# A change to a kernel

A Trainium2 kernel in Tile. Each change is traced through the code before it is run; then its result is given, and at the end why.

## The inputs

The reference program's inputs, by name, type and shape:

~~~text
x: float32 [4, 256, 256]
ctx_512: float32 [4, 64, 64]
g_xattn: float32 [4]
g_ffn: float32 [4]
L0_xattn_Wq: float32 [2048, 256]
L0_xattn_w_kc_q: float32 [16, 128, 192]
L0_xattn_w_kc_kv: float32 [16, 128, 64]
L0_xattn_W_qr: float32 [16, 192, 64]
L0_xattn_W_kr: float32 [16, 64, 64]
L0_xattn_Wo: float32 [256, 2048]
L0_ffn_gate_w: float32 [16, 256]
L0_ffn_gate_b: float32 [16]
L0_ffn_w1: float32 [16, 176, 256]
L0_ffn_b1: float32 [16, 176]
L0_ffn_w2: float32 [16, 256, 176]
L0_ffn_b2: float32 [16, 256]
L0_ffn_w3: float32 [16, 176, 256]
L0_ffn_b3: float32 [16, 176]
L0_ffn_ws1: float32 [352, 256]
L0_ffn_bs1: float32 [352]
L0_ffn_ws2: float32 [256, 352]
L0_ffn_bs2: float32 [256]
L0_ffn_ws3: float32 [352, 256]
L0_ffn_bs3: float32 [352]
L1_xattn_Wq: float32 [2048, 256]
L1_xattn_w_kc_q: float32 [16, 128, 192]
L1_xattn_w_kc_kv: float32 [16, 128, 64]
L1_xattn_W_qr: float32 [16, 192, 64]
L1_xattn_W_kr: float32 [16, 64, 64]
L1_xattn_Wo: float32 [256, 2048]
L1_ffn_w1: float32 [1024, 256]
L1_ffn_b1: float32 [1024]
L1_ffn_w2: float32 [256, 1024]
L1_ffn_b2: float32 [256]
L2_xattn_Wq: float32 [256, 256]
L2_xattn_Wkv_expand: float32 [512, 64]
L2_xattn_Wout: float32 [256, 256]
L2_ffn_weight: float32 [256, 256]
L2_ffn_bias: float32 [256]
L3_xattn_Wq: float32 [256, 256]
L3_xattn_Wkv_expand: float32 [512, 64]
L3_xattn_Wout: float32 [256, 256]
L3_ffn_gate_w: float32 [256, 8]
L3_ffn_w_gate_up: float32 [8, 256, 1024]
L3_ffn_w_down: float32 [8, 512, 256]
L3_ffn_shared_gate_up: float32 [256, 1024]
L3_ffn_shared_down: float32 [512, 256]
~~~

## The kernel

This version passes the check below. Parts that the changes do not touch are left out, as marked.

~~~python
from contextlib import ExitStack
import numpy as np
import concourse.bass as bass
import concourse.tile as tile
from concourse import mybir
from concourse.masks import make_identity
from concourse._compat import with_exitstack
F32 = mybir.dt.float32
BF16 = mybir.dt.bfloat16
F16 = mybir.dt.float16
I32 = mybir.dt.int32
U32 = mybir.dt.uint32
AF = mybir.ActivationFunctionType
ALU = mybir.AluOpType
AX = mybir.AxisListType
P = 128
B, S, D = 4, 256, 256
T = B * S
NT = T // P
TH = 512
NG = T // TH
TPG = TH // P
L, DC = 64, 64
NH, DK, CQ, CQH, R = 16, 128, 192, 96, 64
NP = NH // 2
NQ = NH // 4
EPS = 1e-5
NEG = -1e30
LOWEST = -3e38
TAKEN = 3e38
ROUND = 12582912.0
# ... lines 32 to 36 left out
def _blocks(experts, keep):
    return (T * keep + experts * (P - 1)) // P
# ... lines 39 to 42 left out
BIG = E3 * W3
X0W = E0 * W0
HALF = 16384
EARLY3 = 4
HIDDEN = EARLY3 * W3
C_SLOTS = 3
FIXED = 2 * DC + 8 + 2 * E0 + E0 + 8 + 2 * E3 + 4 + NB0 + 8 + 2 * NT + 1 + L + 2 + 1
FIXED16 = P + NB0 + P + E0 * E0
@with_exitstack
def tile_flamingo(ctx: ExitStack, tc: tile.TileContext, a: dict, out: bass.AP):
    nc = tc.nc
    const = ctx.enter_context(tc.tile_pool(name="const", bufs=1))
    sb = ctx.enter_context(tc.tile_pool(name="sb", bufs=2))
    dram = ctx.enter_context(tc.tile_pool(name="dram", bufs=1, space=bass.MemoryType.DRAM))
    psum = ctx.enter_context(tc.tile_pool(name="psum", bufs=2, space=bass.MemoryType.PSUM))
    def ps_mm():
        return psum.tile([P, 512], F32, tag="mm", name="mm", bufs=4)
    def ps_wide():
        return psum.tile([P, 2, 512], F32, tag="wide", name="wide", bufs=2)
    def t4(shape, name, dtype=F32):
        return sb.tile(shape, dtype, tag="t4", name=name, bufs=6)
    def region(tag, cols, name):
        return sb.tile([P, cols], F32, tag=tag, name=name, bufs=1)
    class Carver:
        def __init__(self, *regions):
            self.left = list(regions)
# ... lines 69 to 81 left out
    def small(shape, name, bufs=3):
        return sb.tile(shape, F32, tag=name, name=name, bufs=bufs)
    kept: dict = {}
    copies = [0]
    def evacuate(dst, src):
        copies[0] += 1
        if copies[0] % 2:
            nc.scalar.copy(dst, src)
        else:
            nc.vector.tensor_copy(dst, src)
    stream = const.tile([P, NT, D], F32, tag="x", name="x")
    x = [stream[:, t, :] for t in range(NT)]
    big = const.tile([P, BIG], F32, tag="big", name="big")
    def load_x(t, engine):
        engine.dma_start(out=x[t], in_=a["x"][t * P : (t + 1) * P, :])
    for t in range(TPG):
        load_x(t, nc.scalar if t % 2 else nc.sync)
    ident = const.tile([P, P], F32, tag="ident", name="ident")
    make_identity(nc, ident)
    ones = const.tile([P, P], F32, tag="ones", name="ones")
    nc.gpsimd.memset(ones, 1.0)
    eps = const.tile([P, 1], F32, tag="eps", name="eps")
    nc.gpsimd.memset(eps, EPS)
    def output_bias(name, src):
        c = const.tile([P, D], F32, tag="b2", name=name)
        nc.gpsimd.dma_start(out=c[: src.shape[0]], in_=src)
        return c
    fixed = const.tile([P, FIXED], F32, tag="fixed", name="fixed")
    fixed16 = const.tile([P, FIXED16], F16, tag="fixed16", name="fixed16")
    left, left16 = [fixed], [fixed16]
    def take(n, pieces=left):
        cut, pieces[0] = pieces[0][:, :n], pieces[0][:, n:]
        return cut
# ... lines 115 to 130 left out
    before = take(P, left16)
    upto = take(E0 * E0, left16).rearrange("p (e f) -> p e f", e=E0)
    ones16 = const.tile([P, P], F16, tag="ones16", name="ones16")
    causal16 = const.tile([P, L], BF16, tag="causal16", name="causal16")
    ident16 = const.tile([P, P], BF16, tag="ident16", name="ident16")
    bias_0 = const.tile([96, 2 * F0], BF16, tag="bias_0", name="bias_0")
    shared_is = const.tile([96, 2], BF16, tag="shared_is", name="shared_is")
    bd_k = const.tile([P, B, P], F32, tag="bd_k", name="bd_k")
    ctxT = const.tile([DC, B, 2, L], F32, tag="ctxT", name="ctxT")
    tg = const.tile([P, 8], F32, tag="tg", name="tg")
    def whole(src, parts=P):
        def load(w):
            nc.sync.dma_start(out=w[:parts, : src.shape[1]], in_=src)
        return load
    def halves(src, n):
        def load(w):
            nc.sync.dma_start(
                out=w[:, : n * src.shape[1]].rearrange("p (c f) -> p c f", c=n),
                in_=src.rearrange("(c p) f -> p c f", p=P),
            )
        return load
    def head_attention(layer, quant):
        def load(w):
            nc.sync.dma_start(out=w[:, :1024], in_=a[f"L{layer}_q_out"])
            nc.sync.dma_start(out=w[:DC, 1024:1536], in_=a[f"L{layer}_kv"])
            if quant:
                nc.sync.dma_start(
                    out=w[:, 1536:2048].rearrange("p (c d) -> p c d", c=2),
                    in_=a["L2_weight"].rearrange("(c p) d -> p c d", p=P),
                )
        return load
# ... lines 162 to 171 left out
    at = [0, 0]
    def issue(upto=C_SLOTS):
        while at[0] < len(loads) and at[0] - at[1] < upto:
            name, load = loads[at[0]]
            w = sb.tile([P, 2048], F32, tag="C", name=f"w_{name}", bufs=C_SLOTS)
            load(w)
            loaded[name] = w
            at[0] += 1
    def used(name):
        del loaded[name]
        at[1] += 1
        issue()
    def load_experts0(lo, hi):
        w = big[:, lo * W0 : hi * W0].rearrange("p (e n) -> p e n", n=W0)
        for name, parts, at, n in (("w13", P, 0, W0U), ("w2", FC0, W0U, 2 * D)):
            nc.sync.dma_start(
                out=w[:parts, :, at : at + n],
                in_=a[f"L0_{name}"][:, lo * n : hi * n].rearrange("p (e n) -> p e n", n=n),
            )
    def load_experts3(lo, hi, after=None):
        for e in range(lo, hi):
            w = big[:, e * W3 : (e + 1) * W3]
            for name, at, n in (("w_gate_up", 0, 2), ("w_down", 4 * F3, 4)):
# ... lines 195 to 199 left out
                if after is not None:
                    tc.add_manual_dep(
# ... lines 202 to 222 left out
    context = sb.tile([P, 512], F32, tag="low", name="context", bufs=1)
    ctx2, kvr = (context[:, i * B * DC : (i + 1) * B * DC].rearrange("p (b d) -> p b d", b=B) for i in range(2))
    nc.sync.dma_start(out=ctx2.rearrange("p b d -> p (b d)"), in_=a["ctx"])
    b2_0 = const.tile([P, D], F32, tag="b2", name="b2_0")[:X0]
    nc.sync.dma_start(out=b2_0, in_=a["L0_b2"])
    def prepare():
# ... lines 229 to 244 left out
        ps = ps_mm()
# ... lines 246 to 249 left out
        ps = ps_mm()
# ... lines 251 to 254 left out
        bias_t = sb.tile([P, 512], F32, tag="low", name="bias_t", bufs=1)[:96, : 2 * F0]
# ... lines 256 to 275 left out
    sums0 = [dram.tile([T + P, D], F32, tag=f"sums0{i}", name=f"sums0{i}") for i in range(2)]
    sums3 = [dram.tile([T + P, D], F32, tag="sums3", name="sums3")]
    def zeroed(rows, zeros):
        nc.sync.dma_start(out=rows.rearrange("(p r) d -> p (r d)", p=P), in_=zeros[:, : rows.shape[0] * D // P])
    def tiled(rows, layer):
        order = "(p t) d -> p t d" if layer == 0 else "(t p) d -> p t d"
        return rows[:T].rearrange(order, t=NT)
    def keep_rows(sums, layer):
        for t in range(NT):
            nc.sync.dma_start(out=tiled(sums, layer)[:, t, :], in_=x[t])
    def layernorm(g, scalar=False):
        mv = small([P, TPG, 2], "mv")
        for i in range(TPG):
            st = small([P, 6], "st")
            nc.vector.bn_stats(st, x[g * TPG + i])
            nc.vector.bn_aggr(mv[:, i, :], st)
        rstd = small([P, TPG], "rstd")
        nc.scalar.activation(rstd, mv[:, :, 1], AF.Sqrt, bias=eps)
        nc.vector.reciprocal(rstd, rstd)
        xn = []
        if scalar:
            shift = small([P, TPG], "shift")
            nc.vector.scalar_tensor_tensor(shift, mv[:, :, 0], -1.0, rstd, ALU.mult, ALU.mult)
        for i in range(TPG):
            n = sb.tile([P, D], F32, tag="xn", name="xn", bufs=6)
            if scalar:
                nc.scalar.activation(n, x[g * TPG + i], AF.Identity, bias=shift[:, i : i + 1], scale=rstd[:, i : i + 1])
                xn.append(n)
                continue
            kept["normal"] = nc.vector.tensor_scalar(
                n, x[g * TPG + i], mv[:, i, 0:1], rstd[:, i : i + 1], ALU.subtract, ALU.mult
            )
            xn.append(n)
        return xn
    def transposed(tiles, dtype=F32):
        xT = sb.tile([P, 2, TH], dtype, tag="xT", name="xT", bufs=2)
        for c in range(2):
            ps = ps_mm()
            for i, n in enumerate(tiles):
                nc.tensor.transpose(ps[:, i * P : (i + 1) * P], n[:, c * P : (c + 1) * P], ident)
            evacuate(xT[:, c, :], ps)
        return xT
    def normalised():
        out = []
        for g in range(NG):
            xn = layernorm(g)
            out.append((transposed(xn), xn))
        return out
    def mm2(ps, w, xT):
        for c in range(2):
            nc.tensor.matmul(ps, w(c), xT[:, c, :], start=(c == 0), stop=(c == 1))
    def exponentials(e, src):
        groups, n = e.shape[1], e.shape[2]
        mx = sb.tile([P, 16], F32, tag="mx", name="mx", bufs=3)[:, :groups]
        nc.vector.tensor_reduce(mx, src, AX.X, ALU.max)
        nc.vector.tensor_tensor(e, src, mx.unsqueeze(2).to_broadcast([P, groups, n]), ALU.subtract)
        nc.scalar.activation(e, e, AF.Exp)
    def weights(e):
        groups, n = e.shape[1], e.shape[2]
        sm = sb.tile([P, 16], F32, tag="sm", name="sm", bufs=3)[:, :groups]
        nc.vector.tensor_reduce(sm, e, AX.X, ALU.add)
        nc.vector.reciprocal(sm, sm)
        nc.gpsimd.tensor_tensor(e, e, sm.unsqueeze(2).to_broadcast([P, groups, n]), ALU.mult)
    def softmax_inplace(e, src):
        exponentials(e, src)
        weights(e)
    def transposed_pairs(e):
        aT = t4([P, NP, P], "attnT")
        ev = e.rearrange("p h l -> p (h l)")
        for half in range(2):
            ps = ps_mm()
            for i in range(4):
                pr = half * 4 + i
                nc.tensor.transpose(ps[:, i * P : (i + 1) * P], ev[:, pr * P : (pr + 1) * P], ident)
            nc.scalar.copy(aT[:, half * 4 : half * 4 + 4, :].rearrange("p i t -> p (i t)"), ps)
        return aT
    def gated_add(t, ps, gate):
        nc.vector.scalar_tensor_tensor(x[t], ps, gate, x[t], ALU.mult, ALU.add)
    def in_flight(scores, attend, gate, beside=iter(())):
        made, outs = {}, {}
        for i in range(NT + 3):
            next(beside, None)
            if i < NT:
                made[i] = scores(i)
            if i >= 3:
                gated_add(i - 3, outs.pop(i - 3)[:, :D], gate)
            if 1 <= i <= NT:
                weights(made[i - 1])
            if 2 <= i < NT + 2:
                outs[i - 2] = attend(i - 2, made.pop(i - 2))
    def in_turn(n, first, second):
        pending = None
        for i in range(n):
            made = first(i)
            if pending is not None:
                second(i - 1, pending)
            pending = made
        second(n - 1, pending)
# ... lines 374 to 376 left out
        rest = wqk[:, 1024:1536].rearrange("p (f s d) -> p f s d", f=NQ, s=2)
        rT = w_rk0[:, : NP * CQ].rearrange("r (h q) -> r h q", h=NP)
        kT = w_rk0[:, NP * CQ :].rearrange("r (h d) -> r h d", h=NP)
        for f2 in range(NQ // 2):
# ... lines 381 to 448 left out
    def fold_output(w_kv, parts):
        wvo = sb.tile([P, NP, D], F32, tag="wvo", name="wvo", bufs=1)
# ... lines 451 to 472 left out
    def at_once(steps):
        while True:
            try:
                next(steps)
            except StopIteration as end:
                return end.value
    def streamed(name, cols, n):
        return [
            lambda i=i: (loaded[f"{name}{i}"][:, :cols], n, lambda: used(f"{name}{i}")) for i in range(2)
        ]
    def latents():
        t = big[:, HALF:].rearrange("p (g r t) -> p g r t", g=NG, r=NP)
        return [t[:, g] for g in range(NG)]
    def latent_attend(qcT, wvo, gate, swapped=False):
        vos: dict = {}
        def values(b):
            v = region(("wqk", "weff")[b % 2], 2048, "vo").rearrange("p (q j o) -> p q j o", q=4, j=2)
            for r in range(2):
# ... lines 491 to 521 left out
        def attend(t, e):
            aT, vo = transposed_pairs(e), vos[t // 2]
            ps = ps_mm()
            for s in range(NP):
                nc.tensor.matmul(ps[:, :D], aT[:, s, :], vo[:, s, :], start=(s == 0), stop=(s == NP - 1))
            return ps
        in_flight(scores, attend, gate)
    def attention0(gate):
# ... lines 530 to 594 left out
        def finished(f, g):
            for up, ps in enumerate(sums.pop((f, g))):
                last.append(nc.scalar.copy(qcT[g][:, 2 * f + up, :], ps))
# ... lines 598 to 622 left out
        tc.add_manual_dep(
# ... lines 624 to 628 left out
        wvo = at_once(output)
        for e in (0, 4, 8):
            load_experts0(e, e + 4)
        latent_attend(qcT, wvo, gate, swapped=True)
# ... lines 633 to 662 left out
        for j, ps in enumerate(pss):
# ... lines 664 to 683 left out
        wvo = yield from fold_output(loaded["L1_kv"][:, : NH * DC], streamed("L1_wo", 2048, NP))
        used("L1_kv")
        return weff, wvo
    def attention1(gate):
        weff, wvo = kept.pop("fold1")
        qcT = latents()
        xT = [transposed(layernorm(0))]
        for g in range(NG):
            for pr in range(NP):
                if g == 0 and pr == NP // 2:
                    xT.append(transposed(layernorm(1)))
                ps = ps_mm()
                mm2(ps, lambda c: weff[:, c, pr * P : (pr + 1) * P], xT[g])
                evacuate(qcT[g][:, pr, :], ps)
        latent_attend(qcT, wvo, gate)
    def keys_values(layer, kbd, vbd):
        kept[layer] = kbd, vbd = (
            kbd.rearrange("p (h b i l) -> p h b i l", h=2, b=B, i=4),
            vbd.rearrange("p (b r j d) -> p b r j d", b=B, r=NP, j=2),
        )
        w_kv = loaded[f"L{layer}"][:DC, 1024:1536]
        nc.gpsimd.memset(vbd, 0.0)
        yield
        for half in range(2):
            ps = ps_mm()
            kT = ps[:, : B * L].rearrange("p (b l) -> p b l", b=B)
            nc.tensor.matmul(kT, w_kv[:, half * P : (half + 1) * P], ctxT[:, :, 0, :], start=True, stop=True)
            if layer == 3:
                for i in range(4):
                    nc.scalar.mul(kbd[:, half, :, i, :], kT, which[:, i : i + 1])
                yield
                continue
            for b in range(B):
                nc.vector.tensor_tensor(
                    kbd[:, half, b],
                    kT[:, b : b + 1, :].to_broadcast([P, 4, L]),
                    which.unsqueeze(2).to_broadcast([P, 4, L]),
                    ALU.mult,
                )
        for b in range(B):
            ps = ps_mm()
            nc.tensor.matmul(
                ps[:, :D], ctxT[:, b].rearrange("d j l -> d (j l)"), w_kv[:, D : 2 * D], start=True, stop=True
            )
            psv = ps[:, :D].rearrange("p (r j d) -> p r j d", r=NP, j=2)
            for j in range(2):
                rows = slice(j * L, (j + 1) * L)
                if layer == 3:
                    nc.scalar.copy(vbd[rows, b, :, j, :], psv[rows, :, j, :])
                else:
                    evacuate(vbd[rows, b, :, j, :], psv[rows, :, j, :])
            yield
    def attention23(layer, gate, beside):
        kbd, vbd = kept.pop(layer)
        w = loaded[f"L{layer}"]
        w_q = w[:, :512].rearrange("p (c o) -> p c o", c=2)
        w_o = w[:, 512:1024].rearrange("p (c o) -> p c o", c=2)
        products, qT = [], []
        for g in range(NG):
            xT = transposed(layernorm(g, layer == 3))
            pss = [ps_mm() for _ in range(2)]
            for half, ps in enumerate(pss):
                mm2(ps, lambda c: w_q[:, c, half * P : (half + 1) * P], xT)
            products.append(pss)
        for pss in products:
            q = sb.tile([P, 2, TH], F32, tag="xT", name="qT", bufs=2)
            for half, ps in enumerate(pss):
                nc.scalar.mul(q[:, half, :], ps, 0.25)
            qT.append(q)
        def scores(t):
            g, i = divmod(t, TPG)
            ps = ps_wide()
            masked = t % 2 == 0
            if masked:
                for a in range(2):
                    nc.tensor.matmul(
                        ps[:, a, :].rearrange("p (h l) -> p h l", l=L),
                        ident16,
                        causal16.unsqueeze(1).to_broadcast([P, 8, L]),
                        start=True,
                        stop=False,
                    )
            for half in range(2):
# ... lines 767 to 776 left out
            src = ps.rearrange("p a (h l) -> p (a h) l", l=L)
            mx = small([P, NH], "mx")
            nc.vector.tensor_reduce(mx, src, AX.X, ALU.max)
            for a in range(2):
                nc.vector.tensor_tensor(
# ... lines 782 to 784 left out
                    .rearrange("p (f i) -> p f i", f=2)
                    .unsqueeze(3)
                    .to_broadcast([P, 2, 4, L]),
                    ALU.subtract,
                )
            nc.scalar.activation(e, e, AF.Exp)
            return e
        def attend(t, e):
# ... lines 793 to 800 left out
                    start=True,
                    stop=True,
                    tile_position=(0, r * 32),
                )
            cT = sb.tile([P, 2 * P], F32, tag="xn", name="ctxTok", bufs=6)
            nc.scalar.copy(cT, ps[:, : 2 * P])
            ps = ps_mm()
            for half in range(2):
                nc.tensor.matmul(
                    ps[:, :D], cT[:, half * P : (half + 1) * P], w_o[:, half, :], start=(half == 0), stop=(half == 1)
                )
            return ps
        in_flight(scores, attend, gate, beside)
        if layer == 3:
            used("L3")
    def keyed(layer, gate):
        beside = iter(())
        if layer == 2:
            values = region("wqk", 2048, "values")
            for _ in keys_values(2, region("weff", 2048, "kbd2"), values[:, :1024]):
                pass
            beside = keys_values(3, region("wvo", 2048, "kbd3"), values[:, 1024:])
        attention23(layer, gate, beside)
        for _ in beside:
            pass
    def chosen(xT, w, n, keep, bias, gate, extra, cut):
        lg = ps_mm()
        for t in range(NT):
            g, i = divmod(t, TPG)
            for c in range(2):
                nc.tensor.matmul(
                    lg[:, t * n : (t + 1) * n], xT[g][:, c, i * P : (i + 1) * P], w[:, c, :], start=(c == 0), stop=(c == 1)
                )
        probs = cut([P, NT, n])
        softmax_inplace(probs, lg[:, : NT * n].rearrange("p (t e) -> p t e", e=n))
        yield
        m = n + 8 - keep
        ranked = cut([P, NT, m])
        nc.vector.memset(ranked[:, :, n:], LOWEST)
        if bias is None:
            nc.vector.tensor_copy(ranked[:, :, :n], probs)
        else:
            nc.vector.tensor_tensor(
                ranked[:, :, :n], probs, bias.unsqueeze(1).to_broadcast([P, NT, n]), ALU.add
            )
        top = cut([P, NT, 8])
        for t in range(NT):
            nc.vector.max(top[:, t, :], ranked[:, t, :n])
        nc.vector.memset(top[:, :, keep:], LOWEST)
        taken = cut([P, NT, m])
        for t in range(NT):
            nc.vector.match_replace(
                out=taken[:, t, :], in_to_replace=top[:, t, :], in_values=ranked[:, t, :], imm_value=TAKEN
            )
        yield
        mask = cut([P, NT, n])
        nc.vector.tensor_tensor(mask, taken[:, :, :n], ranked[:, :, :n], ALU.not_equal)
        cw = sb.tile([P, NT, X0], F32, tag="cw", name="cw", bufs=1)[:, :, : n + extra]
        if extra:
            nc.gpsimd.memset(cw[:, :, n:], 1.0)
        nc.vector.tensor_tensor(cw[:, :, :n], mask, probs, ALU.mult)
        if bias is None:
            total = small([P, NT], "total", 1)
            nc.vector.tensor_reduce(total, top[:, :, :keep], AX.X, ALU.add)
            nc.vector.reciprocal(total, total)
            nc.vector.tensor_tensor(
                cw[:, :, :n], cw[:, :, :n], total.unsqueeze(2).to_broadcast([P, NT, n]), ALU.mult
            )
        gated = cut([P, NT, n])
        nc.vector.tensor_scalar(gated, cw[:, :, :n], gate, None, ALU.mult)
        yield
        return cw, gated, mask
    def placed(mask, n, keep, nb, stride, number, cut, keeping):
        order = [cut([P, NT, 8 + n]) for _ in range(2)]
        for o in order:
            nc.gpsimd.memset(o[:, :, :8], 0.0)
        nc.vector.tensor_copy(order[0][:, :, 8:], mask)
        m16 = cut([P, NT + 1, n], F16)
        nc.vector.memset(m16[:, NT, :], 0.0)
        nc.vector.tensor_copy(m16[:, :NT, :], mask)
        ps = ps_mm()
        pos_ps = ps[:, : (NT + 1) * n].rearrange("p (t e) -> p t e", e=n)
        nc.tensor.matmul(pos_ps, before, m16, start=True, stop=False)
        for j in range(1, NT + 1):
            nc.tensor.matmul(pos_ps[:, j:, :], ones16, m16[:, : NT + 1 - j, :], start=False, stop=(j == NT))
        step, at = 1, 0
        while step < n:
            a_, b_ = order[at], order[1 - at]
            nc.vector.tensor_tensor(b_[:, :, 8:], a_[:, :, 8:], a_[:, :, 8 - step : 8 - step + n], ALU.add)
            step, at = 2 * step, 1 - at
        rank = cut([P, NT, n])
        nc.vector.tensor_tensor(rank, order[at][:, :, 8:], mask, ALU.mult)
        yield
        pos = cut([P, NT + 1, n])
        nc.vector.tensor_copy(pos, pos_ps)
# ... lines 896 to 900 left out
        nc.vector.tensor_tensor(
            per[:, :, :8],
            pos[:, NT, :].unsqueeze(2).to_broadcast([P, n, 8]),
            full.unsqueeze(1).to_broadcast([P, n, 8]),
            ALU.is_gt,
        )
        nc.vector.tensor_reduce(nblocks, per[:, :, :8], AX.X, ALU.add)
        nc.vector.tensor_tensor(
            per, nblocks.unsqueeze(1).to_broadcast([P, n, n]), upto[:, :n, :n], ALU.mult
        )
        nc.vector.tensor_reduce(ends, per, AX.X, ALU.add)
        nc.vector.tensor_tensor(first, ends, nblocks, ALU.subtract)
        place_of = cut([P, NT, n])
        nc.vector.scalar_tensor_tensor(
            place_of, first.unsqueeze(1).to_broadcast([P, NT, n]), float(P), pos[:, :NT, :], ALU.mult, ALU.add
        )
        yield
        dest = cut([P, keep * NT])
        rank2, place2 = (v.rearrange("p t e -> p (t e)") for v in (rank, place_of))
        for k in range(keep):
            nc.vector.scalar_tensor_tensor(own[:, k, :], rank2, float(k + 1), place2, ALU.is_equal, ALU.mult)
        nc.vector.tensor_reduce(dest, own.rearrange("p k (t e) -> p (k t) e", e=n), AX.X, ALU.add)
        blk = cut([P, keep * NT])
        off = cut([P, keep * NT])
        nc.vector.tensor_scalar(blk, dest, (1.0 - P) / 2, 1.0 / P, ALU.add, ALU.mult)
        nc.vector.tensor_scalar(blk, blk, ROUND, None, ALU.add)
        nc.vector.tensor_scalar(blk, blk, ROUND, None, ALU.subtract)
# ... lines 928 to 931 left out
        ps = ps_mm()
# ... lines 933 to 958 left out
        offset = keeping([1, nb], I32)
# ... lines 960 to 971 left out
    def stored(normal, layer, n):
        xd = dram.tile([T, D + n], F32, tag=f"xd{layer}", name=f"xd{layer}")
        for g, xn in enumerate(normal):
            for i, n in enumerate(xn):
                t = g * TPG + i
                nc.sync.dma_start(out=tiled(xd, layer)[:, t, :D], in_=n)
        return xd
    def with_weights(xd, layer, gated):
        nc.sync.dma_start(out=tiled(xd, layer)[:, :, D:], in_=gated)
    class Experts:
        def __init__(self, route, xd, n, nb, stride, width, chunk, sums, w, bias, hTs, between):
            self.gather, self.scatter, self.expert, self.offset, self.used = route
            self.xd, self.experts, self.nb, self.stride = xd, n, nb, stride
            self.width, self.chunk, self.n = width, chunk, width // chunk
            self.sums, self.w, self.bias, self.hTs = sums, w, bias, hTs
            self.between = between
            self.ring = [sb.tile([P, 4, D], F32, tag="xT", name="ring", bufs=2) for _ in range(2)]
            self.weight: dict = {}
            self.xs: dict = {}
            self.at: dict = {}
            self.st: dict = {}
        def fetch(self, b):
            xs = sb.tile([P, D + self.experts], F32, tag="xn", name="xs", bufs=6)
            nc.gpsimd.indirect_dma_start(
                out=xs,
                out_offset=None,
                in_=self.xd,
                in_offset=bass.IndirectOffsetOnAxis(ap=self.gather[:, b : b + 1].bitcast(U32), axis=0),
            )
            self.xs[b] = xs
# ... lines 1002 to 1023 left out
        def up(self, b):
            st, r, n = self.st[b], self.at[b], self.width
            ps = ps_wide()
            s = st[:, D : D + n]
            if self.bias is not None:
                nc.tensor.matmul(
                    ps[:, 0, : 2 * n], self.bias[1][:, b : b + 1].to_broadcast([96, P]), self.bias[0], start=True, stop=False
                )
                for c in range(2):
                    nc.tensor.matmul(
                        ps[:, 0, : 2 * n],
                        st[:, c * P : (c + 1) * P],
                        self.w[:, bass.ds(r + c * 2 * n, 2 * n)],
                        start=False,
                        stop=(c == 1),
                    )
                gate, lin = ps[:, 0, :n], ps[:, 0, n : 2 * n]
            else:
                for c in range(2):
                    for k in range(2):
                        nc.tensor.matmul(
                            ps[:, k, :n],
                            st[:, c * P : (c + 1) * P],
                            self.w[:, bass.ds(r + (2 * c + k) * n, n)],
                            start=(c == 0),
                            stop=(c == 1),
                        )
                gate, lin = ps[:, 0, :n], ps[:, 1, :n]
            nc.scalar.activation(s, gate, AF.Silu)
            nc.vector.scalar_tensor_tensor(s, lin, self.weight.pop(b), s, ALU.mult, ALU.mult)
        def turn_hidden(self, b):
            st, f = self.st[b], self.chunk
            ps = ps_mm()
            for j in range(self.n):
                nc.tensor.transpose(ps[:f, j * P : (j + 1) * P], st[:, D + j * f : D + (j + 1) * f], ident)
            hT = self.hTs(st, b)
            nc.scalar.copy(hT, ps[:f, : self.n * P])
            self.st[b] = st, hT
        def down(self, b):
            (st, hT), r = self.st.pop(b), self.at.pop(b) + 4 * self.width
            ps = ps_mm()
            for j in range(self.n):
                nc.tensor.matmul(
                    ps[:, :D],
                    hT[:, j * P : (j + 1) * P],
                    self.w[: self.chunk, bass.ds(r + j * D, D)],
                    start=(j == 0),
                    stop=(j == self.n - 1),
                )
            y = self.ring[b // 4 % 2][:, b % 4, :]
            if b % 2:
                nc.vector.tensor_copy(y, ps[:, :D])
            else:
                nc.scalar.copy(y, ps[:, :D])
            nc.gpsimd.indirect_dma_start(
                out=self.sums[b % len(self.sums)],
                out_offset=bass.IndirectOffsetOnAxis(ap=self.scatter[:, b : b + 1].bitcast(U32), axis=0),
                in_=y,
                in_offset=None,
                compute_op=ALU.add,
            )
        def run(self, sure):
            self.blocks(0, sure, self.between)
            used = nc.values_load(self.used, min_val=0, max_val=self.nb)
            with tc.If(used > sure):
                self.blocks(sure, self.nb, lambda i: None)
# ... lines 1090 to 1104 left out
    def behind(later, sooner):
        tc.add_manual_dep(
            later.ins,
            sooner.ins.name,
            mybir.DependencyInfo(mybir.DependencyClass.NoSync, mybir.DependencyReason.DATA),
            reason="not sooner",
        )
    def in_three(n, first, second, third):
        for i in range(n + 2):
            for k, f in enumerate((first, second, third)):
                if 0 <= i - k < n:
                    f(i - k)
    def ffn0(gate):
# ... lines 1118 to 1123 left out
        def routing():
            cw, gated, mask = yield from chosen(xT, gate0, E0, K0, gate0_b, gate, 2, cut)
            route.append(cw)
            with_weights(xd, 0, gated)
            route.append((yield from placed(mask, E0, K0, NB0, W0, number0, cut, places)))
# ... lines 1129 to 1133 left out
        def up(t):
            g, i = divmod(t, TPG)
            ps = ps_wide()
            for j in range(2):
                nc.tensor.matmul(
                    ps[:, j, : 2 * F0], shared_is[:, j : j + 1].to_broadcast([96, P]), bias_0, start=True, stop=False
                )
            for c in range(2):
                for j in range(2):
                    nc.tensor.matmul(
                        ps[:, j, : 2 * F0], xT[g][:, c, i * P : (i + 1) * P], s13[:, j, c, :], start=False, stop=(c == 1)
                    )
            st = t4([P, 1024], "shared")
            s = st[:, : 2 * F0].rearrange("p (j f) -> p j f", j=2)
            nc.scalar.activation(s, ps[:, :, :F0], AF.Silu)
            nc.vector.tensor_tensor(s, ps[:, :, F0 : 2 * F0], s, ALU.mult)
            held[t] = st
            next(steps, None)
        def turn(t):
            ps = ps_mm()
            for j in range(4):
                nc.tensor.transpose(ps[:FC0, j * P : (j + 1) * P], held[t][:, j * FC0 : (j + 1) * FC0], ident)
            nc.scalar.copy(held[t][:FC0, 512:], ps[:FC0])
            next(steps, None)
        def down(t):
            hT = held.pop(t)[:FC0, 512:]
            ps = ps_mm()
            for j in range(4):
                nc.tensor.matmul(
                    ps[:, :D], hT[:, j * P : (j + 1) * P], s2[:, j // 2, j % 2, :], start=(j == 0), stop=False
                )
            pt = ps_mm()
            nc.tensor.transpose(pt[:X0, :P], route[0][:, t, :], ident)
            cwT = sb.tile([P, D], F32, tag="xn", name="cwT", bufs=6)[:X0, :P]
            nc.scalar.copy(cwT, pt[:X0, :P])
            nc.tensor.matmul(ps[:, :D], cwT, b2_0, start=False, stop=True)
            gated_add(t, ps[:, :D], gate)
        in_three(NT, up, turn, down)
        for _ in steps:
# ... lines 1173 to 1180 left out
        def hTs(st, b):
            return st[:FC0, 432:688]
# ... lines 1183 to 1185 left out
        def between(i):
            if i % 3 == 2 and not ended:
                try:
                    next(fold)
                except StopIteration as end:
                    ended.append(end.value)
            if i > 32 and ended:
                next(ternary, None)
        moe = Experts(placing, xd, E0, NB0, W0, F0, FC0, sums0, big[:, : E0 * W0], (bias_0, choice), hTs, between)
        moe.run(SURE0)
        kept["fold1"] = ended[0]
        for t in range(NT):
            if t % TPG == 0:
                tiles = slice(t, t + TPG)
                nc.sync.dma_start(out=stream[:, tiles, :], in_=tiled(sums0[0], 0)[:, tiles, :])
                more = t4([P, TPG, D], "more")
                nc.scalar.dma_start(out=more, in_=tiled(sums0[1], 0)[:, tiles, :])
            if t % 2 == 0:
                two, its = slice(t, t + 2), slice(t % TPG, t % TPG + 2)
                done = nc.vector.tensor_tensor(stream[:, two, :], stream[:, two, :], more[:, its, :], ALU.add)
        load_experts3(0, EARLY3, done)
        for _ in ternary:
            pass
    def ffn3(gate):
        normal = normalised()
        xT = [xt for xt, _ in normal]
        xd = stored([xn for _, xn in normal], 3, E3)
        cut = Carver(*(region(tag, 2048, "scratch3") for tag in ("weff", "wqk")))
        route: list = []
        def routing():
            _, gated, mask = yield from chosen(xT, gate3, E3, K3, None, gate, 0, cut)
            with_weights(xd, 3, gated)
            route.append((yield from placed(mask, E3, K3, NB3, W3, number3, cut, cut)))
        steps = routing()
        next(steps)
        gu = loaded["L3_sgu"].rearrange("p (c k n) -> p c k n", c=2, k=2)
        dn = loaded["L3_sd"][:, :1024].rearrange("p (f o) -> p f o", f=4)
        held: dict = {}
        def up(t):
            g, i = divmod(t, TPG)
            ps = ps_wide()
            for c in range(2):
                for k in range(2):
                    nc.tensor.matmul(
                        ps[:, k, :], xT[g][:, c, i * P : (i + 1) * P], gu[:, c, k, :], start=(c == 0), stop=(c == 1)
                    )
            st = t4([P, 1024], "shared")
            s = st[:, :F3]
            nc.scalar.activation(s, ps[:, 0, :], AF.Silu)
            nc.vector.tensor_tensor(s, ps[:, 1, :], s, ALU.mult)
            held[t] = st
            next(steps, None)
        def turn(t):
            ps = ps_mm()
            for j in range(4):
                nc.tensor.transpose(ps[:, j * P : (j + 1) * P], held[t][:, j * P : (j + 1) * P], ident)
            nc.scalar.copy(held[t][:, 512:], ps)
            next(steps, None)
        def down(t):
            hT = held.pop(t)[:, 512:]
            ps = ps_mm()
            for j in range(4):
                nc.tensor.matmul(ps[:, :D], hT[:, j * P : (j + 1) * P], dn[:, j, :], start=(j == 0), stop=(j == 3))
            gated_add(t, ps[:, :D], gate)
        in_three(NT, up, turn, down)
        for _ in steps:
            pass
        used("L3_sgu")
        used("L3_sd")
        keep_rows(sums3[0], 3)
        hidden = region("wvo", 2048, "hidden3")
        def hTs(st, b):
            return hidden[:, (b % 4) * 512 : (b % 4 + 1) * 512]
        moe = Experts(route[0], xd, E3, NB3, W3, F3, P, sums3, big, None, hTs, lambda i: None)
        moe.run(SURE3)
    def ternary(k):
        return loaded[f"L1_w{k}"][:, :1024].bitcast(BF16)
    def three_terms(terms, v, rest):
        nc.scalar.copy(terms[0], v)
        nc.gpsimd.tensor_tensor(rest, v, terms[0], ALU.subtract)
        nc.vector.tensor_copy(terms[1], rest)
        nc.vector.tensor_tensor(terms[2], rest, terms[1], ALU.subtract)
    def ternary1():
        n = D * 1024
        sums = small([P, 2], "sums", 1)
        for k in range(2):
            part = small([P, 16], "part", 2)
            for i in range(4):
                nc.vector.tensor_reduce(
                    part[:, i * 4 : (i + 1) * 4],
                    loaded[f"L1_w{k + 1}"][:, i * 512 : (i + 1) * 512].rearrange("p (a b) -> p a b", a=4),
                    AX.X,
                    ALU.add,
                    apply_absolute_value=True,
                )
                yield
            nc.vector.tensor_reduce(sums[:, k : k + 1], part, AX.X, ALU.add)
        ps = ps_mm()
        nc.tensor.matmul(ps[:, :2], ones, sums, start=True, stop=True)
        thr = small([P, 2], "thr", 1)
        nthr = small([P, 2], "nthr", 1)
        nc.vector.tensor_scalar(thr, ps[:, :2], 1.0 / n, 0.7, ALU.mult, ALU.mult)
        nc.vector.tensor_scalar(nthr, thr, -1.0, None, ALU.mult)
        for k in range(2):
            for i in range(4):
                v = loaded[f"L1_w{k + 1}"][:, i * 512 : (i + 1) * 512]
                low = sb.tile([P, 512], F32, tag="low", name="low", bufs=1)
                nc.vector.tensor_scalar(low, v, nthr[:, k : k + 1], None, ALU.is_le)
                nc.vector.scalar_tensor_tensor(
                    ternary(k + 1)[:, i * 512 : (i + 1) * 512], v, thr[:, k : k + 1], low, ALU.is_ge, ALU.subtract
                )
                yield
    def ffn1(gate):
        b2_1 = output_bias("b2_1", a["L1_b2"].partition_broadcast(P))
        w1 = ternary(1).rearrange("p (c f) -> p c f", c=2)
        w2 = ternary(2).rearrange("p (f o) -> p f o", f=8)
        hidden = big[:, HIDDEN:].bitcast(BF16).rearrange("p (g k f t) -> p g k f t", g=NG, k=3, f=8)
        def inputs(g):
            two = sb.tile([P, 2, 2, TH], BF16, tag="xT", name="xT", bufs=2)
            more = t4([P, 1024], "more")
            third = more[:, :512].bitcast(BF16).rearrange("p (c t) -> p c t", c=2)
            xn = layernorm(g)
            for c in range(2):
                ps = ps_mm()
                for i, n in enumerate(xn):
                    nc.tensor.transpose(ps[:, i * P : (i + 1) * P], n[:, c * P : (c + 1) * P], ident)
                rest = more[:, 512:]
                nc.scalar.copy(two[:, 0, c, :], ps)
                nc.vector.tensor_tensor(rest, ps, two[:, 0, c, :], ALU.subtract)
                nc.scalar.copy(two[:, 1, c, :], rest)
                nc.vector.tensor_tensor(third[:, c, :], rest, two[:, 1, c, :], ALU.subtract)
            return two[:, 0], two[:, 1], third
        xT = [inputs(0)]
        def up(g):
            for f2 in range(4):
                if g == 0 and f2 == 2:
                    xT.append(inputs(1))
                h = t4([P, 2, TH], "h")
                for j in range(2):
                    f = 2 * f2 + j
                    ps = ps_mm()
                    for k, term in enumerate(xT[g]):
                        for c in range(2):
                            nc.tensor.matmul(
                                ps,
                                w1[:, c, f * P : (f + 1) * P],
                                term[:, c, :],
                                start=(k == 0 and c == 0),
                                stop=(k == 2 and c == 1),
                            )
                    nc.scalar.activation(h[:, j, :], ps, AF.Gelu, bias=b1_1[:, f : f + 1])
                three_terms([hidden[:, g, k, 2 * f2 : 2 * f2 + 2, :] for k in range(3)], h, h)
            return hidden[:, g]
        def down(g, terms):
            for i in range(TPG):
                ps = ps_mm()
                for f in range(8):
                    for k in range(3):
                        nc.tensor.matmul(
                            ps[:, :D],
                            terms[:, k, f, i * P : (i + 1) * P],
                            w2[:, f, :],
                            start=(f == 0 and k == 0),
                            stop=(f == 7 and k == 2),
                        )
                y = sb.tile([P, D], F32, tag="xn", name="y", bufs=6)
                nc.vector.tensor_tensor(y, ps[:, :D], b2_1, ALU.add)
                gated_add(g * TPG + i, y, gate)
        in_turn(NG, up, down)
        used("L1_w1")
        used("L1_w2")
        load_experts3(EARLY3, E3)
    def weights2(gate):
        w = loaded["L2"][:, 1536:2048].rearrange("p (c d) -> p c d", c=2)
        ws = small([P, 2], "ws", 1)
        inv = small([P, 2], "wsi", 1)
        largest = nc.vector.tensor_reduce(ws, w, AX.X, ALU.max, apply_absolute_value=True)
        behind(largest, kept["normal"])
        nc.vector.tensor_scalar(ws, ws, 1e-8, 1.0 / 127.0, ALU.max, ALU.mult)
        nc.vector.reciprocal(inv, ws)
        wq = t4([P, 2, D], "wq")
        for c in range(2):
            q = wq[:, c, :]
            nc.vector.tensor_scalar(q, w[:, c, :], inv[:, c : c + 1], ROUND, ALU.mult, ALU.add)
            nc.vector.tensor_scalar(q, q, ROUND, 127.0, ALU.subtract, ALU.min)
            nc.vector.tensor_scalar(q, q, -128.0, ws[:, c : c + 1], ALU.max, ALU.mult)
        nc.vector.tensor_scalar(wq, wq, gate, None, ALU.mult)
        wqT = sb.tile([P, 768], F32, tag="hits", name="wqT", bufs=1)[:, :512].rearrange("p (d o) -> p d o", d=2)
        ps = ps_mm()
        for d in range(2):
            for c in range(2):
                nc.tensor.transpose(
                    ps[:, d * D + c * P : d * D + (c + 1) * P], wq[:, c, d * P : (d + 1) * P], ident
                )
        nc.scalar.copy(wqT.rearrange("p d o -> p (d o)"), ps)
        return wqT
    def ffn2(gate):
        bias_2 = output_bias("bias_2", a["L2_bias"].partition_broadcast(P))
        used("L2")
        wqT = kept.pop("weights2")
        nc.gpsimd.tensor_tensor(bias_2, bias_2, gate.to_broadcast([P, D]), ALU.mult)
        for g in range(NG):
            xn = layernorm(g, True)
            tiles = stream[:, g * TPG : (g + 1) * TPG, :]
            nc.gpsimd.tensor_tensor(tiles, tiles, bias_2.unsqueeze(1).to_broadcast([P, TPG, D]), ALU.add)
            xs = small([P, TPG], "xs")
            xi = small([P, TPG], "xi")
            for i, n in enumerate(xn):
                nc.vector.tensor_reduce(xs[:, i : i + 1], n, AX.X, ALU.max, apply_absolute_value=True)
            nc.vector.tensor_scalar(xs, xs, 1.0 / 127.0, 1e-12, ALU.mult, ALU.max)
            nc.vector.reciprocal(xi, xs)
            for i, n in enumerate(xn):
                nc.vector.tensor_scalar(n, n, xi[:, i : i + 1], 127.0, ALU.mult, ALU.min)
                nc.vector.tensor_scalar(n, n, ROUND, ROUND, ALU.add, ALU.subtract)
            xqT = transposed(xn)
            for i in range(TPG):
                ps = ps_mm()
                for d in range(2):
                    nc.tensor.matmul(
                        ps[:, :D], xqT[:, d, i * P : (i + 1) * P], wqT[:, d, :], start=(d == 0), stop=(d == 1)
                    )
                gated_add(g * TPG + i, ps[:, :D], xs[:, i : i + 1])
    steps = [
        attention0,
        ffn0,
        attention1,
        ffn1,
        lambda gate: keyed(2, gate),
        ffn2,
        lambda gate: keyed(3, gate),
        ffn3,
    ]
    for i, step in enumerate(steps):
        k = 4 * (i % 2) + i // 2
        if step is ffn1:
            kept["weights2"] = weights2(tg[:, 6:7])
        step(tg[:, k : k + 1])
    for i in range(4):
        rows = slice(i * T // 4, (i + 1) * T // 4)
        to, of = (v[rows].rearrange("(p r) d -> p (r d)", r=4) for v in (out, sums3[0]))
        engine = nc.scalar if i % 2 else nc.sync
        engine.dma_start(out=to, in_=of)
def _rope(length, dim):
    f32 = np.float32
    inv = f32(1.0) / np.power(f32(10000.0), np.arange(0, dim, 2, dtype=f32) / f32(dim))
    f = np.arange(length, dtype=f32)[:, None] * inv[None, :].astype(f32)
    return np.repeat(np.sin(f), 2, axis=-1), np.repeat(np.cos(f), 2, axis=-1)
def _halves(w):
    return w.reshape(2, P, -1).transpose(1, 0, 2).reshape(P, -1)
def _layout(i):
    a = {
        "x": i["x"].reshape(T, D),
        "ctx": np.tile(i["ctx_512"].transpose(1, 0, 2).reshape(L, -1), (2, 1)),
# ... lines 1439 to 1442 left out
    a["ropeq"] = np.stack([np.tile(ropeq[:64], (2, 1, 1, 1)), np.tile(ropeq[64:], (4, 1, 1, 1))], axis=1)
# ... lines 1444 to 1446 left out
    ropek = np.tile(np.stack([cos, sin], axis=1), (2, 1, 1))
    for n in (0, 1):
# ... lines 1449 to 1460 left out
        if n == 0:
# ... lines 1462 to 1464 left out
            a["L0_qk"] = np.concatenate([wq, kc], axis=2)
        else:
            a["L1_qr"] = w["W_qr"].reshape(NH, 2, CQH, R).transpose(2, 1, 0, 3).reshape(CQH, -1)
            kr = w["W_kr"].reshape(NP, 2, DC, R).transpose(1, 3, 0, 2).reshape(2 * R, -1)
# ... lines 1469 to 1483 left out
    a["L0_b13"] = np.tile(np.pad(np.concatenate([b1, b3], axis=1), ((0, 32 - X0), (0, 0))), (3, 1))
# ... lines 1485 to 1493 left out
    a["L2_weight"] = i["L2_ffn_weight"]
    a["L2_bias"] = i["L2_ffn_bias"]
    for k in ("w_gate_up", "w_down", "shared_gate_up", "shared_down"):
        a[f"L3_{k}"] = i[f"L3_ffn_{k}"]
    a["fixed"], a["fixed16"] = _fixed(i, ropek)
    return {k: np.ascontiguousarray(v) for k, v in a.items()}
def _fixed(i, ropek):
# ... lines 1501 to 1524 left out
    def beside(parts, dtype):
        parts = [p.reshape(P, -1) if p.ndim > 1 else np.tile(p, (P, 1)) for p in parts]
        return np.concatenate(parts, axis=1).astype(dtype)
    return beside(wide, np.float32), beside(narrow, np.float16)
def kernel(**inputs):
# ... lines 1530 to 1534 left out
    aps = {
        k[3:]: nc.dram_tensor(k, v.shape, mybir.dt.from_np(v.dtype), kind="ExternalInput").ap()
        for k, v in arrays.items()
    }
    out = nc.dram_tensor("out_dram", (T, D), F32, kind="ExternalOutput").ap()
# ... lines 1540 to 1544 left out
~~~

## The check

Each version is built for the chip and then run in the instruction-level simulator with its race detector on. The run must end, and the outputs must be finite and agree with the reference within bounds. A version can fail by a data race, a semaphore race, a deadlock, NaN or inf, wrong values, a read of memory that it has not written, or a refusal by the build. The simulator fills memory that was never written with NaN and refuses most reads of bytes that still belong to an earlier tile. Tile gives a tile its slot at its first write; tiles of one tag take their slots in the order in which the code first writes them, while other ready work may be reordered; a deadlock over slots is found when the kernel is built.

## Change 1, to the kernel above

~~~diff
--- before.py
+++ after.py
@@ -813,13 +813,19 @@
         in_flight(scores, attend, gate, beside)
         if layer == 3:
             used("L3")
+    def beside2(keys):
+        for i in range(NT + 3):
+            if i == NT + 1:
+                kept["rounded"] = rounded(0)
+            next(keys, None)
+            yield
     def keyed(layer, gate):
         beside = iter(())
         if layer == 2:
             values = region("wqk", 2048, "values")
             for _ in keys_values(2, region("weff", 2048, "kbd2"), values[:, :1024]):
                 pass
-            beside = keys_values(3, region("wvo", 2048, "kbd3"), values[:, 1024:])
+            beside = beside2(keys_values(3, region("wvo", 2048, "kbd3"), values[:, 1024:]))
         attention23(layer, gate, beside)
         for _ in beside:
             pass
@@ -1260,10 +1266,10 @@
         moe.run(SURE3)
     def ternary(k):
         return loaded[f"L1_w{k}"][:, :1024].bitcast(BF16)
-    def three_terms(terms, v, rest):
+    def three_terms(terms, v, rest, scalar):
         nc.scalar.copy(terms[0], v)
-        nc.gpsimd.tensor_tensor(rest, v, terms[0], ALU.subtract)
-        nc.vector.tensor_copy(terms[1], rest)
+        nc.vector.tensor_tensor(rest, v, terms[0], ALU.subtract)
+        (nc.scalar.copy if scalar else nc.vector.tensor_copy)(terms[1], rest)
         nc.vector.tensor_tensor(terms[2], rest, terms[1], ALU.subtract)
     def ternary1():
         n = D * 1024
@@ -1318,7 +1324,7 @@
         xT = [inputs(0)]
         def up(g):
             for f2 in range(4):
-                if g == 0 and f2 == 2:
+                if g == 0 and f2 == 1:
                     xT.append(inputs(1))
                 h = t4([P, 2, TH], "h")
                 for j in range(2):
@@ -1334,7 +1340,7 @@
                                 stop=(k == 2 and c == 1),
                             )
                     nc.scalar.activation(h[:, j, :], ps, AF.Gelu, bias=b1_1[:, f : f + 1])
-                three_terms([hidden[:, g, k, 2 * f2 : 2 * f2 + 2, :] for k in range(3)], h, h)
+                three_terms([hidden[:, g, k, 2 * f2 : 2 * f2 + 2, :] for k in range(3)], h, h, f2 % 2 == 1)
             return hidden[:, g]
         def down(g, terms):
             for i in range(TPG):
@@ -1378,33 +1384,35 @@
                     ps[:, d * D + c * P : d * D + (c + 1) * P], wq[:, c, d * P : (d + 1) * P], ident
                 )
         nc.scalar.copy(wqT.rearrange("p d o -> p (d o)"), ps)
-        return wqT
+        bias_2 = output_bias("bias_2", a["L2_bias"].partition_broadcast(P))
+        nc.vector.tensor_scalar(bias_2, bias_2, gate, None, ALU.mult)
+        return wqT, bias_2
+    def rounded(g):
+        xn = layernorm(g, True)
+        xs = small([P, TPG], "xs")
+        xi = small([P, TPG], "xi")
+        for i, n in enumerate(xn):
+            nc.vector.tensor_reduce(xs[:, i : i + 1], n, AX.X, ALU.max, apply_absolute_value=True)
+        nc.vector.tensor_scalar(xs, xs, 1.0 / 127.0, 1e-12, ALU.mult, ALU.max)
+        nc.vector.reciprocal(xi, xs)
+        for i, n in enumerate(xn):
+            nc.vector.tensor_scalar(n, n, xi[:, i : i + 1], ROUND, ALU.mult, ALU.add)
+            nc.vector.tensor_scalar(n, n, ROUND, xs[:, i : i + 1], ALU.subtract, ALU.mult)
+        return xn
     def ffn2(gate):
-        bias_2 = output_bias("bias_2", a["L2_bias"].partition_broadcast(P))
         used("L2")
-        wqT = kept.pop("weights2")
-        nc.gpsimd.tensor_tensor(bias_2, bias_2, gate.to_broadcast([P, D]), ALU.mult)
+        wqT, bias_2 = kept.pop("weights2")
         for g in range(NG):
-            xn = layernorm(g, True)
-            tiles = stream[:, g * TPG : (g + 1) * TPG, :]
-            nc.gpsimd.tensor_tensor(tiles, tiles, bias_2.unsqueeze(1).to_broadcast([P, TPG, D]), ALU.add)
-            xs = small([P, TPG], "xs")
-            xi = small([P, TPG], "xi")
-            for i, n in enumerate(xn):
-                nc.vector.tensor_reduce(xs[:, i : i + 1], n, AX.X, ALU.max, apply_absolute_value=True)
-            nc.vector.tensor_scalar(xs, xs, 1.0 / 127.0, 1e-12, ALU.mult, ALU.max)
-            nc.vector.reciprocal(xi, xs)
-            for i, n in enumerate(xn):
-                nc.vector.tensor_scalar(n, n, xi[:, i : i + 1], 127.0, ALU.mult, ALU.min)
-                nc.vector.tensor_scalar(n, n, ROUND, ROUND, ALU.add, ALU.subtract)
-            xqT = transposed(xn)
+            xqT = transposed(kept.pop("rounded") if g == 0 else rounded(g))
             for i in range(TPG):
+                t = g * TPG + i
                 ps = ps_mm()
+                nc.tensor.matmul(ps[:, :D], ones[:1], bias_2[:1], start=True, stop=False)
                 for d in range(2):
                     nc.tensor.matmul(
-                        ps[:, :D], xqT[:, d, i * P : (i + 1) * P], wqT[:, d, :], start=(d == 0), stop=(d == 1)
+                        ps[:, :D], xqT[:, d, i * P : (i + 1) * P], wqT[:, d, :], start=False, stop=(d == 1)
                     )
-                gated_add(g * TPG + i, ps[:, :D], xs[:, i : i + 1])
+                nc.vector.tensor_tensor(x[t], ps[:, :D], x[t], ALU.add)
     steps = [
         attention0,
         ffn0,
~~~

### Trace

1. The diff, hunk by hunk.
 - `beside2(keys)` is new. It advances the layer-3 key/value generator and, at `i == NT + 1`, stores `kept["rounded"]`. `keyed(2)` passes it as `beside`. It touches tags `xn`, `mv`, `st`, `rstd`, `shift`, `xs`, `xi`.
 - `three_terms` gains `scalar`. Its first subtraction goes from GpSimd to Vector, and the second copy may go to Scalar. It touches the `h` tiles (tag `t4`) and `hidden` in `big`.
 - `inputs(1)` is issued at `f2 == 1` instead of 2. It touches tags `xT`, `t4`, `xn`, `mm`, `mv`, `st`, `rstd`.
 - `weights2` now creates `bias_2` through `output_bias` (pool `const`, tag `b2`), scales it by the gate and returns `wqT, bias_2`.
 - `rounded(g)` is new and writes normalised, rounded and rescaled rows in tag `xn`.
 - `ffn2` drops its own `bias_2`, pops `rounded`, adds a K=1 matmul of `ones[:1]` and `bias_2[:1]`, and ends with a plain add into `x[t]`.

2. `beside2` timing. `in_flight` runs i = 0..10 with NT = 8, and `next(beside, None)` comes first in each trip. At i = 0 it only advances `keys`. At i = 9 it calls `rounded(0)`, which reads `x[0..3]`. `gated_add(i - 3, ...)` begins at i = 3, so by the end of i = 8 the tiles 0..5 have been updated. Are rows 0..3 final for the attention step? Yes: t = 3 was added at i = 6. The remaining adds, t = 6 and 7, touch other tiles.

3. Does `keys` finish? `keys_values(3, ...)` yields once after the memset, twice in the `half` loop (`layer == 3`) and four times over b, so 7 yields and an eighth call to end. `beside2` calls it 11 times. The k and v blocks are therefore written in full before `keyed(3)` pops them.

4. `xn` slots, six of them. At i = 9 `rounded(0)` takes four and holds them until `transposed` in `ffn2`. After that, `attend(7)` in the same trip takes one `ctxTok`. Four plus one fits in six, and earlier `ctxTok` tiles are released by their own matmuls. At i = 10 there is no `attend`. In `ffn2`, `rounded(1)` is written in code after `transposed` of the first four, whose transposes depend on nothing later. No cycle there. Each of the `small` tags that `rounded` uses has three slots; it uses one each of `mv`, `rstd`, `shift`, `xs`, `xi` per call, and the `st` tiles are short-lived.

5. `three_terms`. `rest` and `v` are both `h`. `terms[0]` is copied from `h`, then `h = h - terms[0]` element on element in place on Vector, then `terms[1]` copies `h`, then `terms[2] = h - terms[1]`. All operands are in SBUF, with fp32 and BF16 views as before. Is the Scalar copy to BF16 in SBUF legal? It is the same form as `nc.scalar.copy(terms[0], v)`. The cross-engine steps are dependencies on tiles, which Tile orders. The values stay the same.

6. `inputs(1)` at `f2 == 1`. `xT` has two slots: `inputs(0)` holds one and `inputs(1)` takes the other. In `t4` (six slots) the live tiles are `more` of group 0, `more` of group 1 and short-lived `h` tiles. `wq` from `weights2` ends at its transposes. These fit.

7. `rounded` arithmetic. `n * xi + ROUND` is stored in fp32, which rounds to an integer. `n - ROUND` is then exact and is multiplied by `xs`. `xi` is the reciprocal of max|n|/127, so the magnitude stays at about 127, and dropping the `min` matters only by a reciprocal error far below one half. The scale now sits in the matmul input instead of in `gated_add`. The product is the same up to fp32 rounding.

8. The bias matmul in `ffn2`. `ones[:1]` is [1, 128] and `bias_2[:1]` is [1, 256], so the result is [128, 256] with the bias in every row. `start=True` is on this first matmul and `start=False` on the two that follow, with `stop` at d = 1: one group in one bank of `mm`. Gate column: `ffn2` is step 5, so k = 4·1 + 2 = 6, which matches `tg[:, 6:7]`. The values are right if the tile is held.

9. Who else owns the slot of `bias_2`? `output_bias` does `c = const.tile([P, D], F32, tag="b2", name=name)`, and `const` has `bufs=1`. Tag `b2` thus has one slot. Its tiles in code order before the change were `b2_0` (read in `ffn0`'s `down`), `b2_1` (read in `ffn1`) and `bias_2` (read in `ffn2`). Each finished before the next needed the slot.

10. The order after the change. The driver loop reads
 `if step is ffn1: kept["weights2"] = weights2(tg[:, 6:7])`, then `step(tg[:, k : k + 1])`.
 So at i = 3 the code first writes `bias_2` by DMA, inside `weights2`. Then `ffn1` opens with `b2_1 = output_bias("b2_1", a["L1_b2"].partition_broadcast(P))`, the next tile of tag `b2`. The tiles are first written in code order, so `bias_2` gets the slot once `b2_0` is released, and `b2_1` waits for the release of `bias_2`.

11. When is `bias_2` released? Its last accessors are the eight matmuls `nc.tensor.matmul(ps[:, :D], ones[:1], bias_2[:1], start=True, stop=False)` in `ffn2`. Could those run before `ffn1` is done, since the operands alone are ready? Each needs a `mm` PSUM tile, and `mm` has four slots handed out in code order. In `ffn1`, `down(0)` takes a `mm` tile for each of four i, and it is released only by `nc.vector.tensor_tensor(y, ps[:, :D], b2_1, ALU.add)`. That add needs `b2_1` written. Eight such tiles come up over two groups, more than the four slots, and `keyed(2)` and `ffn2` take theirs only afterwards.

12. The loop closes: the write of `b2_1` waits for the release of `bias_2`; that release waits for the `ffn2` matmuls; those wait for `mm` slots; and those slots wait for adds that read `b2_1`. The later groups also follow the data: in `ffn2` the t = 0 slot is evacuated by an add into `x[t]` after products of `xqT`, which come from `rounded(0)`, which reads the `x` that `ffn1` writes through `y`. With at most four `mm` tiles live, all eight bias matmuls cannot finish without that chain. No schedule avoids it.

13. Remaining places. `wqT` in tag `hits` lives over the same span as before. `used("L2")` in `ffn2` still precedes nothing that reads `L2`. `ones` is a `const` tile under its own tag and has no such conflict.

14. Weighing. The placement of `rounded(0)`, the `xn` count, the arithmetic and the new matmul group all hold. The single-slot tag `b2` is the certain fault: `bias_2` is written before `b2_1` and read after it. It is expected to be met while the kernel is built, as a deadlock over slots, before any value is computed.

Verdict before the run: it deadlocks (chance of passing: 3 in 100).

### Result

The version deadlocked.

~~~text
DeadlockException: Deadlock detected!
Tile b2_1_5041 (needed by I-5042, InstDMACopy from kernel.py::107) is waiting for a slot of tag 'b2' of pool 'const' (bufs=1); all of that tag's slots are held by bias_2_5038.
Tile w_L3_sgu_5526 (needed by I-5527, InstDMACopy from kernel.py::147) is waiting for a slot of tag 'C' of pool 'sb' (bufs=3); all of that tag's slots are held by w_L1_w2_3250, w_L2_3366, w_L3_5523.
Tile mm_5411 (needed by I-5412, InstMatmult from kernel.py::1350) is waiting for a slot of tag 'mm' (without tag= or offset=, a tile's tag is its name) of pool 'psum' (bufs=4); all of that tag's slots are held by mm_5299, mm_5327, mm_5355, mm_5383.
If the tiles on a line above must be live at the same time, raise bufs= for their tag or give some of them another tag.
  line 1548, in kernel: with tile.TileContext(nc) as tc:
~~~

## Trying a fix

Steps 10 to 12 already found this: b2_1_5041 waits on the one slot of 'b2' held by bias_2_5038, and mm_5411 is starved behind it. The repair must first write bias_2 after ffn1, as ffn2 did before, without claiming SBUF for another slot.

~~~diff
--- before.py
+++ after.py
@@ -1385,7 +1385,5 @@
                 )
         nc.scalar.copy(wqT.rearrange("p d o -> p (d o)"), ps)
-        bias_2 = output_bias("bias_2", a["L2_bias"].partition_broadcast(P))
-        nc.vector.tensor_scalar(bias_2, bias_2, gate, None, ALU.mult)
-        return wqT, bias_2
+        return wqT
     def rounded(g):
         xn = layernorm(g, True)
@@ -1402,5 +1400,7 @@
     def ffn2(gate):
         used("L2")
-        wqT, bias_2 = kept.pop("weights2")
+        wqT = kept.pop("weights2")
+        bias_2 = output_bias("bias_2", a["L2_bias"].partition_broadcast(P))
+        nc.vector.tensor_scalar(bias_2, bias_2, gate, None, ALU.mult)
         for g in range(NG):
             xqT = transposed(kept.pop("rounded") if g == 0 else rounded(g))
~~~

Tag 'b2' again serves b2_0, b2_1, bias_2 in the order of their use, so b2_1 waits only for reads in ffn0. No tile or byte is added, and ffn2 receives the same gate column, 6. The waits on 'C' and 'mm' should clear with it. What remains is a second fault hidden by the deadlock: the four 'xn' tiles of rounded(0) beside ctxTok, five of six slots, or values after the new rounding. Both counts look sound. Chance of passing: 88 in 100.

The patched version passed the check.

The patched version passed, so the one order of tag `b2` was the whole fault for the check; it was not run on a chip. The patch cures it and gives up only the early load and scaling of `bias_2` in `weights2`. "must first write bias_2 after ffn1" is too strong: `wqT` uses `[:, :512]` of a `[P, 768]` tile, whose last 256 columns could hold the bias.

## Why change 1 failed

The rule comes from the text on the check, the build message and the code: a tag with `bufs=1` has one slot, handed out in the order of first writes and held until its tile's last use. `output_bias` puts its tile in `const` under `tag="b2"`, which is the tag of `b2_0` too. Before the change, `output_bias("bias_2", ...)` stood at the head of `ffn2`, after the last read of `b2_1`.

On a chip. The build stops while the instructions are being ordered, so no program exists and nothing reaches a chip.

The trace in hindsight. The trace's verdict was right, and steps 10 to 12 decided it. Recounted: `ffn1` is index 3 of `steps`; `ffn2` issues 2 × 4 = 8 bias matmuls; `down` takes 8 `mm` tiles against 4 slots.

The patched version keeps `beside2`, the early `inputs(1)`, the new `three_terms`, the arithmetic of `rounded` and the bias matmul, and the check accepted them together; this closes the doubts of steps 2 to 8 for the simulator. Step 4 on `attend`, and step 9 and the fix in taking `b2_0`, `b2_1` and `bias_2` for all the tiles of tag `b2`, leaned on code that is partly left out.

The trace did not foresee the `C` line of the message. It was a consequence: it went away with no edit to that tag.

To carry over. When a change moves a tile's first write ahead of another phase, list every tile of its tag, also those made through a helper such as `output_bias`, and find those first written, in code order, between the moved write and that tile's last use. Where these and the moved tile outnumber the tag's slots, check that no remaining use of the moved tile waits, through data or through another tag's slots, for a tile that is itself waiting for the moved tile's slot.
